# A change to a kernel

A Trainium2 kernel in Tile for eight cores. Each change is traced through the code before it is run; then its result is given, and at the end why.

## The inputs

From the reference program:

~~~python
kernel_name = 'mk_seq_preln_d1_jaxref_r4_cf9b87'
~~~

The reference program's inputs, by name, type and shape, before any split over the cores:

~~~text
L0_attn_input_tensor: bfloat16 [4, 1024, 256]
L0_attn_ln_gamma: bfloat16 [256]
L0_attn_ln_beta: bfloat16 [256]
L0_attn_W_in: bfloat16 [256, 1160]
L0_attn_b_in: bfloat16 [1160]
L0_attn_A_log: bfloat16 [8]
L0_attn_D_skip: bfloat16 [8]
L0_attn_dt_bias: bfloat16 [8]
L0_attn_W_out: bfloat16 [512, 256]
L0_attn_b_out: bfloat16 [256]
L0_ffn_Wr: bfloat16 [8, 256]
L0_ffn_br: bfloat16 [8]
L0_ffn_Wl1: bfloat16 [8, 256, 1024]
L0_ffn_bl1: bfloat16 [8, 1024]
L0_ffn_Wl2: bfloat16 [8, 512, 256]
L0_ffn_bl2: bfloat16 [8, 256]
L0_ffn_biases_N: bfloat16 [8]
~~~

## The kernel

This version passes the check below. Parts that the changes do not touch are left out, as marked.

~~~python
import concourse.bass as bass
from concourse import mybir
from concourse.libnrt import PhysicalAddress
from concourse.replica_groups import get_dma_mask_from_physical, logical_to_physical_core_id
F32 = mybir.dt.float32
BF = mybir.dt.bfloat16
ACT = mybir.ActivationFunctionType
OP = mybir.AluOpType
EPS = 1e-5
CAP = 64
NT = 4
ORDERED = {mybir.EngineType.PE, mybir.EngineType.Activation, mybir.EngineType.DVE, mybir.EngineType.Pool}
def input_shard_spec():
    return {"L0_attn_input_tensor": (("core_a", "core_b"), "hbm", None)}
def kernel(tc, ins, outs):
    nc = tc.nc
    V, S, G, PE = nc.vector, nc.scalar, nc.gpsimd, nc.tensor
    out = outs[0]
    x = ins["L0_attn_input_tensor"]
    W_in, W_out = ins["L0_attn_W_in"], ins["L0_attn_W_out"]
    Wl1, Wl2 = ins["L0_ffn_Wl1"], ins["L0_ffn_Wl2"]
    with (
        tc.sbuf_pool(name="const", bufs=1) as cp,
        tc.sbuf_pool(name="work", bufs=2) as wp,
        tc.psum_pool(name="ps", bufs=1) as pp,
    ):
        def ps_t():
            return pp.tile([128, 1024], BF, tag="pt", name="pt", bufs=2)
        def ps_m(shape=(128, 512)):
            return pp.tile(list(shape), F32, tag="mm", name="mm", bufs=6)
        x_sb = cp.tile([128, NT, 256], BF, name="x_sb")
# ... lines 32 to 34 left out
        w_in = cp.tile([128, 2, 1160], BF, name="w_in")
        w_inv = W_in[:, :].rearrange("(k p) n -> p k n", p=128)
        nc.scalar.dma_start(out=w_in[:, :, 512:1160], in_=w_inv[:, :, 512:1160])
        vec = cp.tile([4, 128], BF, name="vec")
        nc.sync.dma_start(out=vec[0:2, :], in_=ins["L0_attn_ln_gamma"][:].rearrange("(k p) -> k p", p=128))
        nc.sync.dma_start(out=vec[2:4, :], in_=ins["L0_attn_ln_beta"][:].rearrange("(k p) -> k p", p=128))
        srow = cp.tile([1, 32], BF, name="srow")
        nc.sync.dma_start(out=srow[:, 0:8], in_=ins["L0_attn_A_log"][:].unsqueeze(0))
        nc.sync.dma_start(out=srow[:, 8:16], in_=ins["L0_attn_D_skip"][:].unsqueeze(0))
        hp = cp.tile([128, 256], BF, name="hp")
        V.memset(hp[:], 0.0)
        ones = cp.tile([128, 512], BF, name="ones")
        V.memset(ones[:], 1.0)
        o128 = ones[:, 0:128]
        mhalf = cp.tile([128, 4], F32, name="mhalf")
        V.memset(mhalf[:], -0.5)
        one1 = cp.tile([128, 1], F32, name="one1")
        V.memset(one1[:], 0.0)
        brow = cp.tile([128, 1160], BF, name="brow")
        V.memset(brow[:], 0.0)
        nc.sync.dma_start(out=brow[0:1, :], in_=ins["L0_attn_b_in"][:].unsqueeze(0))
        nc.sync.dma_start(out=brow[1:2, 1152:1160], in_=ins["L0_attn_dt_bias"][:].unsqueeze(0))
        w_cc = cp.tile([128, 2, 128], BF, name="w_cc")
        b_cc = cp.tile([128, 128], BF, name="b_cc")
        V.memset(b_cc[:], 0.0)
        for g in range(2):
            nc.sync.dma_start(out=w_cc[:, :, g * 64 : (g + 1) * 64], in_=w_inv[:, :, 1088:1152])
            nc.sync.dma_start(out=b_cc[0:1, g * 64 : (g + 1) * 64], in_=ins["L0_attn_b_in"][1088:1152].unsqueeze(0))
        nc.sync.dma_start(out=w_in[:, :, 0:512], in_=w_inv[:, :, 0:512])
        w_out = cp.tile([128, 4, 256], BF, name="w_out")
        nc.sync.dma_start(out=w_out[:], in_=W_out[:, :].rearrange("(k p) n -> p k n", p=128))
        bl2 = cp.tile([8, 256], BF, name="bl2")
        nc.sync.dma_start(out=bl2[:], in_=ins["L0_ffn_bl2"][:, :])
        wl1 = cp.tile([128, 8, 2, 1024], BF, name="wl1")
        wl2 = cp.tile([128, 8, 4, 256], BF, name="wl2")
        def load_experts(q, part):
            if part & 1:
                nc.sync.dma_start(
                    out=wl1[:, 2 * q : 2 * q + 2, :, :],
                    in_=Wl1[2 * q : 2 * q + 2, :, :].rearrange("e (k p) n -> p e k n", p=128),
                )
            if part & 2:
                nc.sync.dma_start(
                    out=wl2[:, 2 * q : 2 * q + 2, :, :],
                    in_=Wl2[2 * q : 2 * q + 2, :, :].rearrange("e (k p) n -> p e k n", p=128),
                )
        vec2 = cp.tile([64, 128], BF, name="vec2")
        wr = cp.tile([8, 256], BF, name="wr")
        bo = cp.tile([128, 272], BF, name="bo")
# ... lines 84 to 91 left out
        ident = cp.tile([128, 128], BF, name="ident")
        triU = cp.tile([128, 128], BF, name="triU")
        triS = cp.tile([128, 128], BF, name="triS")
        m1 = cp.tile([128, 128], BF, name="m1")
        triX = cp.tile([128, 128, 8], BF, name="triX")
        iotaX = cp.tile([128, 64, 8], BF, name="iotaX")
        st = cp.tile([128, NT, 6], F32, name="st")
        mv = cp.tile([128, NT, 2], F32, name="mv")
        rv = cp.tile([128, NT], F32, name="rv")
        u = cp.tile([128, NT, 256], BF, name="u")
        nT = cp.tile([128, 2, 512], BF, name="nT")
        vcol = cp.tile([128, 4], F32, name="vcol")
        bc = cp.tile([128, 16], F32, name="bc")
        eA = cp.tile([128, 8], F32, name="eA")
        D_bc = cp.tile([128, 8], BF, name="D_bc")
        dmy = cp.tile([128, 1], F32, name="dmy")
        dt = cp.tile([128, NT, 8], F32, name="dt")
        a = cp.tile([128, NT, 8], BF, name="a")
        ecs = cp.tile([128, 152], F32, name="ecs")
        dtw = cp.tile([128, 2, NT, 8], F32, name="dtw")
        xwF = cp.tile([128, NT, 8, 64], BF, name="xwF")
        DI = cp.tile([128, 8, 128], BF, name="DI")
        xs = cp.tile([128, NT, 8, 64], BF, name="xs")
        xw = cp.tile([128, 3, 8, 64], BF, name="xw")
        dtx = cp.tile([128, NT, 8, 64], BF, name="dtx")
        Bt = cp.tile([128, NT, 64], BF, name="Bt")
        BT = cp.tile([64, 512], BF, name="BT")
        CT = cp.tile([128, 512], BF, name="CT")
        dec = cp.tile([128, NT, 4], F32, name="dec")
        pdec = cp.tile([128, NT, 4], F32, name="pdec")
        H = cp.tile([128, 3, 256], F32, name="H")
        hb = cp.tile([128, NT, 256], BF, name="hb")
        Fb = cp.tile([128, 256], BF, name="Fb")
        aU = cp.tile([128, NT, 128, 8], BF, name="aU")
        M = cp.tile([128, NT, 8, 128], BF, name="M")
        sz = cp.tile([128, NT, 512], BF, name="sz")
        r1 = cp.tile([128, NT], F32, name="r1")
        nm1 = cp.tile([128, NT], F32, name="nm1")
        base = cp.tile([128, NT, 256], F32, name="base")
        vcol2 = cp.tile([128, 64], F32, name="vcol2")
        wrT = cp.tile([128, 2, 16], BF, name="wrT")
        x1 = cp.tile([128, NT, 256], F32, name="x1")
        n2 = cp.tile([128, NT, 256], BF, name="n2")
        ga = [[cp.tile([128, 4, 512], BF, name=f"ga{hf}{j}") for j in range(2)] for hf in range(2)]
        def x2_of(c):
            return ga[c // 2][0][:, 0, c % 2 * 256 : c % 2 * 256 + 256]
        s2 = cp.tile([128, NT, 6], F32, name="s2")
        m2 = cp.tile([128, NT, 2], F32, name="m2")
        def spin(n, w=512):
            pw = ps_m()
            for _ in range(n):
                PE.matmul(pw[:, 0:w], lhsT=o128, rhs=ones[:, 0:w], start=True, stop=True)
        def spin_in(t, n):
            for _ in range(n):
                PE.matmul(t[:, 0:512], lhsT=o128, rhs=ones[:], start=True, stop=True)
        def tok(k, c):
            return nT[:, k, c * 128 : (c + 1) * 128]
        def proj(dst, c, lo, hi):
            PE.matmul(dst, lhsT=tok(0, c), rhs=w_in[:, 0, lo:hi], start=True, stop=False)
            PE.matmul(dst, lhsT=tok(1, c), rhs=w_in[:, 1, lo:hi], start=False, stop=False)
            PE.matmul(dst, lhsT=o128, rhs=brow[:, lo:hi], start=False, stop=True)
        def rows(t):
            return t.rearrange("p h d -> p (h d)")
        def route(logical, target):
            src, dst = logical_to_physical_core_id(logical), logical_to_physical_core_id(target)
            return PhysicalAddress.from_phys(dst), get_dma_mask_from_physical(src, dst)
# ... lines 158 to 161 left out
        ):
# ... lines 163 to 214 left out
            def x_proj(c):
                px[c] = ps_m()
                proj(px[c][:], c, 512, 1024)
# ... lines 218 to 241 left out
            S.activation(out=ecs[:], in_=pcs[:, 0:152], func=ACT.Exp)
            def ec(b, c):
                return ecs[:, 32 * b + 8 * c : 32 * b + 8 * c + 8]
            def a_tri(q, c):
                q.tensor_tensor(out=aU[:, c], in0=triX[:], in1=a[:, c, :].unsqueeze(1).to_broadcast([128, 128, 8]),
                                op=OP.mult)
# ... lines 248 to 251 left out
            def d_mats(c):
                Ls[c] = wp.tile([128, 8, 128], BF, name="L", bufs=4)
                for g in range(2):
                    pD = ps_m()
                    PE.matmul(pD[:], lhsT=m1[:], rhs=aU[:, c, 64 * g : 64 * g + 64, :].rearrange("p t h -> p (t h)"),
                              start=True, stop=True)
                    S.activation(out=Ls[c][:, :, 64 * g : 64 * g + 64], in_=pD[:].rearrange("p (t h) -> p h t", h=8),
                                 func=ACT.Exp)
# ... lines 260 to 265 left out
            def xw_final(c):
                V.tensor_tensor(out=xwF[:, c], in0=px[c][:].rearrange("p (h d) -> p h d", h=8),
                                in1=dtw[:, 0, c, :].unsqueeze(2).to_broadcast([128, 8, 64]), op=OP.mult)
            def xs_copy(c):
                S.copy(out=rows(xs[:, c]), in_=px[c][:])
            def xw_chunk(c):
                G.tensor_tensor(out=xw[:, c], in0=xs[:, c],
                                in1=dtw[:, 1, c, :].unsqueeze(2).to_broadcast([128, 8, 64]), op=OP.mult)
            def dtx_of(c):
                G.tensor_tensor(out=dtx[:, c], in0=xs[:, c],
                                in1=dt[:, c, :].unsqueeze(2).to_broadcast([128, 8, 64]), op=OP.mult)
# ... lines 277 to 286 left out
            for c in (1, 2, 3):
                for g in range(2):
                    ps = slice(64 * g, 64 * g + 64)
                    G.tensor_copy(out=pdec[ps, c], in_=ecs[ps, 120 + 8 * c + 4 * g : 124 + 8 * c + 4 * g])
            pF = ps_m()
            def final_state(c):
                for g in range(2):
                    PE.matmul(pF[64 * g : 64 * g + 64, 0:256], lhsT=Bt[:, c, :],
                              rhs=rows(xwF[:, c, 4 * g : 4 * g + 4, :]), start=(c == 0), stop=(c == 3))
            final_state(0)
            final_state(1)
            pB = ps_m()
            for k in range(2):
                PE.matmul(pB[0:64, :], lhsT=w_in[:, k, 1024:1088], rhs=nT[:, k, :], start=(k == 0), stop=False)
            PE.matmul(pB[0:64, :], lhsT=brow[:, 1024:1088], rhs=ones[:], start=False, stop=True)
            final_state(2)
            final_state(3)
            S.copy(out=Fb[:], in_=pF[:, 0:256])
            S.copy(out=BT[:], in_=pB[0:64, :])
            V.tensor_copy(out=dec[0:64], in_=ecs[0:64, 64:96].rearrange("p (c h) -> p c h", h=8)[:, :, 0:4])
            V.tensor_copy(out=dec[64:128], in_=ecs[64:128, 64:96].rearrange("p (c h) -> p c h", h=8)[:, :, 4:8])
            a_tri(V, 1)
            a_tri(V, 2)
            V.tensor_copy(out=wl1[0:1, 2:8:2, 0, 0:1], in_=Fb[0:1, 0:3].unsqueeze(2))
            V.tensor_copy(out=wl2[0:1, 0:8:2, 0, 0:1], in_=Fb[0:1, 0:4].unsqueeze(2))
            load_experts(0, 2)
            for q in (1, 2, 3):
                load_experts(q, 3)
            pC = ps_m()
            for k in range(2):
                PE.matmul(pC[:], lhsT=w_cc[:, k, :], rhs=nT[:, k, :], start=(k == 0), stop=False)
            PE.matmul(pC[:], lhsT=b_cc[:], rhs=ones[:], start=False, stop=True)
            S.copy(out=CT[:], in_=pC[:])
            Gms = {}
            def gram(c):
                cs = slice(c * 128, (c + 1) * 128)
                pG = ps_m()
                PE.matmul(pG[:, 0:128], lhsT=BT[:, cs], rhs=CT[0:64, cs], start=True, stop=True)
                Gms[c] = wp.tile([128, 128], BF, name="Gm", bufs=3)
                V.tensor_tensor(out=Gms[c][:], in0=pG[:, 0:128], in1=triU[:], op=OP.mult)
            def m_mul(q, c):
                q.tensor_tensor(out=M[:, c, :, :], in0=Ls[c][:],
                                in1=Gms[c][:].unsqueeze(1).to_broadcast([128, 8, 128]), op=OP.mult)
            def h4(t):
                return t.rearrange("p (h d) -> p h d", h=4)
            pSs = {}
            def state_mm(c):
                pSs[c] = ps_m()
                for g in range(2):
                    PE.matmul(pSs[c][64 * g : 64 * g + 64, 0:256], lhsT=Bt[:, c, :],
                              rhs=rows(xw[:, c, 4 * g : 4 * g + 4, :]), start=True, stop=True)
            def state(c):
                if c == 0:
                    V.tensor_copy(out=H[:, 0, :], in_=pSs[c][:, 0:256])
                else:
                    state_decay(V, c)
                    state_add(c)
            hds = {}
            def state_decay(q, c):
                hds[c] = wp.tile([128, 4, 64], F32, name="ht", bufs=5)
                q.tensor_tensor(out=hds[c][:], in0=h4(H[:, c - 1, :]),
                                in1=dec[:, c, :].unsqueeze(2).to_broadcast([128, 4, 64]), op=OP.mult)
            def state_add(c):
                V.tensor_tensor(out=H[:, c, :], in0=rows(hds[c][:]), in1=pSs[c][:, 0:256], op=OP.add)
            for arm in tc.SwitchCoreId([mybir.EngineType.Pool], n=128):
                if arm.logical % 2:
                    cc.wait_inc(cc.sems[4], route(arm.logical - 1, arm.logical)[1].bit_count(), acquire=[hp[:]])
                else:
                    pa, mask = route(arm.logical, arm.logical + 1)
                    cc.remote_dma(hp[:], Fb[:], remote_sem=cc.sems[4], pid=pa.pnc, routing_id=pa.rid,
                                  dma_engine_mask=mask)
            d_mats(1)
            xs_copy(3)
            state_mm(0)
            d_mats(2)
            gram(0)
            gram(1)
            d_mats(3)
            m_mul(V, 0)
            state(0)
            pz = {}
            def z_proj(c):
                pz[c] = ps_m()
                proj(pz[c][:], c, 0, 512)
            hts = {}
            def hp_decay(c):
                hts[c] = wp.tile([128, 4, 64], F32, name="ht", bufs=5)
                G.tensor_tensor(out=hts[c][:], in0=h4(hp[:]),
                                in1=pdec[:, c, :].unsqueeze(2).to_broadcast([128, 4, 64]), op=OP.mult)
            def make_hb(c, q=V):
                q.tensor_tensor(out=hb[:, c, :], in0=rows(hts[c][:]), in1=H[:, c - 1, :], op=OP.add)
            tis, py, ygs, yTs, pIs, pos_ = {}, {}, {}, {}, {}, {}
            def inter_mm(c):
                cs = slice(c * 128, (c + 1) * 128)
                pIs[c] = [ps_m(), ps_m()]
                for g in range(2):
                    ps = slice(64 * g, 64 * g + 64)
                    st_in = hb[ps, c, :] if c else hp[ps, :]
                    PE.matmul(pIs[c][g][:, 0:256], lhsT=CT[ps, cs], rhs=st_in, start=True, stop=True)
            def inter(c, groups=(0, 1)):
                if 0 in groups:
                    tis[c] = wp.tile([128, 8, 64], BF, name="ti", bufs=4)
                for g in groups:
                    V.tensor_tensor(out=tis[c][:, 4 * g : 4 * g + 4, :], in0=h4(pIs[c][g][:, 0:256]),
                                    in1=ec(0, c)[:, 4 * g : 4 * g + 4].unsqueeze(2).to_broadcast([128, 4, 64]),
                                    op=OP.mult)
            def skip_in(c):
                py[c] = ps_m()
                for h in range(8):
                    PE.matmul(py[c][:, h * 64 : (h + 1) * 64], lhsT=DI[:, h, :], rhs=xs[:, c, h, :], start=(h == 0),
                              stop=False)
            def y_in(c):
                if c not in py:
                    skip_in(c)
                for h in range(8):
                    PE.matmul(py[c][:, h * 64 : (h + 1) * 64], lhsT=M[:, c, h, :], rhs=dtx[:, c, h, :], start=False,
                              stop=False)
            def y_out(c):
                PE.matmul(py[c][:], lhsT=ident[:], rhs=rows(tis[c][:]), start=False, stop=True)
                ygs[c] = wp.tile([128, 512], BF, name="yg")
            def y_gate(c):
                V.tensor_tensor(out=ygs[c][:], in0=py[c][:], in1=sz[:, c, :], op=OP.mult)
            def t_stage(c):
                pt = ps_t()
                for k in range(4):
                    PE.transpose(pt[:, k * 128 : (k + 1) * 128], ygs[c][:, k * 128 : (k + 1) * 128], ident[:])
                yTs[c] = wp.tile([128, 4, 128], BF, name="yT")
                S.copy(out=yTs[c][:].rearrange("p k t -> p (k t)"), in_=pt[:, 0:512])
            def base_of(c):
                if c < 2:
                    S.activation(out=base[:, c, :], in_=x_sb[:, c, :], func=ACT.Identity, scale=r1[:, c : c + 1],
                                 bias=nm1[:, c : c + 1])
                else:
                    G.tensor_scalar(out=base[:, c, :], in0=x_sb[:, c, :], scalar1=r1[:, c : c + 1],
                                    scalar2=nm1[:, c : c + 1], op0=OP.mult, op1=OP.add)
            def z_gate(c):
                S.activation(out=sz[:, c, :], in_=pz[c][:], func=ACT.Silu)
            def o_stage(c):
                po = ps_m()
                for k in range(4):
                    PE.matmul(po[:, 0:256], lhsT=yTs[c][:, k, :], rhs=w_out[:, k, :], start=(k == 0), stop=False)
                PE.matmul(po[:, 0:256], lhsT=o128, rhs=bo[:, 0:256], start=False, stop=True)
                pos_[c] = po
            def x_stage(c):
                V.tensor_tensor(out=x1[:, c, :], in0=pos_[c][:, 0:256], in1=base[:, c, :], op=OP.add)
                V.bn_stats(out=s2[:, c, :], in_=x1[:, c, :])
            def aggr(c):
                V.bn_aggr(out=m2[:, c, :], in_=s2[:, c, :])
            rs = cp.tile([128, NT], F32, name="rs")
            n2T = cp.tile([128, NT, 2, 128], BF, name="n2T")
            mk = cp.tile([128, NT, 8], BF, name="mk")
            sc = cp.tile([128, NT, 8], F32, name="sc")
            pos = cp.tile([128, NT, 8], BF, name="pos")
            gw = cp.tile([128, NT, 8], BF, name="gw")
            P = cp.tile([128, NT, 64, 8], BF, name="P")
            PT = cp.tile([128, 2, 2, 8, 128], BF, name="PT")
            gT = cp.tile([8, 2, 2, 128], BF, name="gT")
            cnt = cp.tile([1, NT, 8], F32, name="cnt")
            top = cp.tile([1, 8], F32, name="top")
            over = cp.tile([1, 1], mybir.dt.int32, name="over")
            def r_stats(c):
                V.tensor_scalar(out=rs[:, c : c + 1], in0=m2[:, c, 1:2], scalar1=EPS, scalar2=None, op0=OP.add)
                G.tensor_tensor(out=rs[:, c : c + 1], in0=rs[:, c : c + 1], in1=mhalf[:, 0:1], op=OP.pow)
            def r_norm(c):
                V.tensor_scalar(out=n2[:, c, :], in0=x1[:, c, :], scalar1=m2[:, c, 0:1], scalar2=rs[:, c : c + 1],
                                op0=OP.subtract, op1=OP.mult)
            def r_trans(c, q=None):
                pt = ps_t()
                for k in range(2):
                    PE.transpose(pt[:, k * 128 : (k + 1) * 128], n2[:, c, k * 128 : (k + 1) * 128], ident[:])
                src = pt[:, 0:256].rearrange("p (k t) -> p k t", k=2)
                if q is S:
                    S.copy(out=n2T[:, c], in_=src)
                else:
                    V.tensor_copy(out=n2T[:, c], in_=src)
            def r_top(c):
                o = ps_m()[:, 0:16]
                PE.matmul(o, lhsT=o128, rhs=bo[:, 256:272], start=True, stop=False)
                for k in range(2):
                    PE.matmul(o, lhsT=n2T[:, c, k, :], rhs=wrT[:, k, :], start=False, stop=(k == 1))
                mx = wp.tile([128, 8], F32, name="mx")
                V.max(out=mx[:], in_=o[:, 8:16])
                V.tensor_tensor(out=mk[:, c, :], in0=o[:, 8:16], in1=mx[:, 1:2].to_broadcast([128, 8]), op=OP.is_ge)
                V.tensor_copy(out=sc[:, c, :], in_=o[:, 0:8])
            def r_rank(c):
                pk = ps_m()
                PE.matmul(pk[:, 0:8], lhsT=triS[:], rhs=mk[:, c, :], start=True, stop=True)
                PE.matmul(pk[:, 8:16], lhsT=o128, rhs=mk[:, c, :], start=True, stop=True)
                V.scalar_tensor_tensor(out=pos[:, c, :], in0=mk[:, c, :], scalar=-256.0, in1=pk[:, 0:8],
                                       op0=OP.mult, op1=OP.add)
                V.tensor_copy(out=cnt[:, c, :], in_=pk[0:1, 8:16])
            def count_over():
                V.max(out=top[:], in_=cnt[:].rearrange("p a b -> p (a b)"))
                V.tensor_scalar(out=over[:], in0=top[:, 0:1], scalar1=CAP + 0.5, scalar2=None, op0=OP.is_gt)
            def r_slots(c):
                V.tensor_tensor(out=P[:, c], in0=iotaX[:], in1=pos[:, c, :].unsqueeze(1).to_broadcast([128, 64, 8]),
                                op=OP.is_equal)
            def r_gates(c):
                ms = wp.tile([128, 8], F32, name="ms")
                sS = wp.tile([128, 1], F32, name="sS")
                th = wp.tile([128, 8], F32, name="th")
                V.scalar_tensor_tensor(out=ms[:], in0=sc[:, c, :], scalar=-0.5, in1=mk[:, c, :],
                                       op0=OP.mult, op1=OP.mult, accum_out=sS[:])
                S.activation(out=th[:], in_=sc[:, c, :], func=ACT.Tanh, bias=sS[:])
                V.tensor_scalar(out=th[:], in0=th[:], scalar1=0.5, scalar2=0.5, op0=OP.mult, op1=OP.add)
                V.tensor_tensor(out=gw[:, c, :], in0=th[:], in1=mk[:, c, :], op=OP.mult)
            def r_gather(c):
                hf, i = c // 2, c % 2
                if i == 0:
                    xgs[hf] = wp.tile([128, 8, 2, 2, 64], BF, name="xg")
                for k in range(2):
                    pg = pp.tile([128, 512], F32, tag="pt", name="pg", bufs=2) if hf else ps_m()
                    PE.matmul(pg[:], lhsT=n2[:, c, k * 128 : (k + 1) * 128], rhs=rows(P[:, c]), start=True, stop=True)
                    src = pg[:].rearrange("p (c e) -> p e c", e=8)
                    if k:
                        S.copy(out=xgs[hf][:, :, k, i, :], in_=src)
                    else:
                        V.tensor_copy(out=xgs[hf][:, :, k, i, :], in_=src)
            def r_pw(c):
                G.tensor_tensor(out=P[:, c], in0=P[:, c], in1=gw[:, c, :].unsqueeze(1).to_broadcast([128, 64, 8]),
                                op=OP.mult)
            def r_pt(hf):
                pt = ps_t()
                for i in range(2):
                    for e in range(8):
                        PE.transpose(pt[64 * i : 64 * i + 64, e * 128 : (e + 1) * 128], P[:, 2 * hf + i, :, e], ident[:])
                for i in range(2):
                    ps = slice(64 * i, 64 * i + 64)
                    S.copy(out=rows(PT[ps, hf, i]), in_=pt[ps, :])
            def r_gt(hf):
                pt = pp.tile([128, 1024], BF, tag="mm", name="gtp", bufs=6)
                for i in range(2):
                    PE.transpose(pt[0:8, i * 128 : (i + 1) * 128], gw[:, 2 * hf + i, :], ident[:])
                S.copy(out=gT[:, hf].rearrange("p i t -> p (i t)"), in_=pt[0:8, 0:256])
            ys, hTs, acc, xgs = {}, {}, {}, {}
            def up(hf, e):
                xe = xgs[hf][:, e].rearrange("p k i c -> p k (i c)")
                pa, pb = ps_m(), ps_m()
                for m in range(4):
                    for k in range(2):
                        PE.matmul(pa[:, m * 128 : (m + 1) * 128], lhsT=wl1[:, e, k, m * 128 : (m + 1) * 128],
                                  rhs=xe[:, k, :], start=(k == 0), stop=(k == 1))
                for m in range(4):
                    for k in range(2):
                        PE.matmul(pb[:, m * 128 : (m + 1) * 128],
                                  lhsT=wl1[:, e, k, 512 + m * 128 : 512 + (m + 1) * 128],
                                  rhs=xe[:, k, :], start=(k == 0), stop=(k == 1))
                hT = hTs[hf, e] = wp.tile([128, 4, 128], BF, name="hT")
                for m in range(4):
                    sa = wp.tile([128, 128], BF, name="sa", bufs=4)
                    j = e * 8 + m
                    S.activation(out=sa[:], in_=pa[:, m * 128 : (m + 1) * 128], func=ACT.Silu,
                                 bias=vcol2[:, j : j + 1])
                    V.scalar_tensor_tensor(out=hT[:, m, :], in0=pb[:, m * 128 : (m + 1) * 128],
                                           scalar=vcol2[:, j + 4 : j + 5], in1=sa[:], op0=OP.add, op1=OP.mult)
            def down(hf, e):
                p = pp.tile([128, 512], F32, tag="pt", name="pd", bufs=2)
                hT = hTs.pop((hf, e))
                for m in range(4):
                    PE.matmul(p[:, 0:256], lhsT=hT[:, m, :], rhs=wl2[:, e, m, :], start=(m == 0), stop=(m == 3))
                ys[hf, e] = wp.tile([128, 256], BF, name="ys", bufs=3)
                S.copy(out=ys[hf, e][:], in_=p[:, 0:256])
            def scat(hf, e):
                if e == 0:
                    acc[hf] = ps_m()
                    for i in range(2):
                        PE.matmul(acc[hf][:, i * 256 : i * 256 + 256], lhsT=gT[:, hf, i, :], rhs=bl2[:], start=(i == 0),
                                  stop=False)
                for i in range(2):
                    PE.matmul(acc[hf][:, i * 256 : i * 256 + 256], lhsT=PT[:, hf, i, e, :], rhs=ys[hf, e][:],
                              start=False, stop=(e == 7 and i == 1))
                if e == 7:
                    V.tensor_tensor(out=ga[hf][0][:, 0, :], in0=acc[hf][:],
                                    in1=x1[:, 2 * hf : 2 * hf + 2, :].rearrange("p c d -> p (c d)"), op=OP.add)
            def overflow():
                over_r = nc.values_load(over[:, :], min_val=0, max_val=1)
                with tc.If(over_r > 0):
                    iotaY = aU[:, 0, 0:64, :]
                    V.tensor_scalar(out=iotaY, in0=iotaX[:], scalar1=float(CAP), scalar2=None, op0=OP.add)
                    P2 = aU[:, 1].rearrange("p (i s) e -> p i s e", i=2)
                    xg2 = M[:, 0:2].rearrange("p a (z k) (i s) -> p (a z) k i s", k=2, i=2)
                    PT2 = M[:, 2]
                    hT2 = M[:, 3, 0:4, :]
                    sa2 = aU[:, 2, 0:64, :].rearrange("p t h -> p (t h)")
                    pt2 = aU[:, 2, 96:112, :].rearrange("p t h -> p (t h)")
                    ys2 = aU[:, 2, 64:96, :].rearrange("p t h -> p (t h)")
                    for hf in range(2):
                        dst = (lambda c: x1[:, c, :]) if hf else x2_of
                        for i in range(2):
                            c = 2 * hf + i
                            V.tensor_tensor(out=P2[:, i], in0=iotaY,
                                            in1=pos[:, c, :].unsqueeze(1).to_broadcast([128, 64, 8]),
                                            op=OP.is_equal)
                            for k in range(2):
                                pg = ps_m()
                                PE.matmul(pg[:], lhsT=n2[:, c, k * 128 : (k + 1) * 128], rhs=rows(P2[:, i]),
                                          start=True, stop=True)
                                V.tensor_copy(out=xg2[:, :, k, i, :], in_=pg[:].rearrange("p (c e) -> p e c", e=8))
                            V.tensor_tensor(out=P2[:, i], in0=P2[:, i],
                                            in1=gw[:, c, :].unsqueeze(1).to_broadcast([128, 64, 8]), op=OP.mult)
                        pt = ps_t()
                        for i in range(2):
                            for e in range(8):
                                PE.transpose(pt[64 * i : 64 * i + 64, e * 128 : (e + 1) * 128], P2[:, i, :, e], ident[:])
                        S.copy(out=PT2.rearrange("p e t -> p (e t)"), in_=pt[:])
                        with tc.For_i(0, 8, 1) as e:
                            pa, pb = ps_m(), ps_m()
                            for m in range(8):
                                for k in range(2):
                                    PE.matmul((pb if m > 3 else pa)[:, m % 4 * 128 : m % 4 * 128 + 128],
                                              lhsT=wl1[:, bass.ds(e, 1), k, m * 128 : (m + 1) * 128].rearrange("p a m -> p (a m)"),
                                              rhs=xg2[:, bass.ds(e, 1), k].rearrange("p a i s -> p (a i s)"),
                                              start=(k == 0), stop=(k == 1))
                            for m in range(4):
                                ms = slice(m * 128, (m + 1) * 128)
                                S.activation(out=sa2[:, ms], in_=pa[:, ms], func=ACT.Silu,
                                             bias=vcol2[:, bass.ds(e * 8 + m, 1)])
                                V.scalar_tensor_tensor(out=hT2[:, m, :], in0=pb[:, ms],
                                                       scalar=vcol2[:, bass.ds(e * 8 + m + 4, 1)],
                                                       in1=sa2[:, ms], op0=OP.add, op1=OP.mult)
                            p = ps_m()
                            for m in range(4):
                                PE.matmul(p[:, 0:256], lhsT=hT2[:, m, :],
                                          rhs=wl2[:, bass.ds(e, 1), m, :].rearrange("p a m -> p (a m)"), start=(m == 0),
                                          stop=(m == 3))
                            S.copy(out=ys2, in_=p[:, 0:256])
                            V.tensor_copy(out=pt2, in_=PT2[:, bass.ds(e, 1), :].rearrange("p a t -> p (a t)"))
                            for i in range(2):
                                ps = slice(64 * i, 64 * i + 64)
                                pa = ps_m()
                                PE.matmul(pa[:, 0:256], lhsT=pt2[ps, :],
                                          rhs=ys2[ps, :], start=True, stop=True)
                                V.tensor_tensor(out=dst(2 * hf + i), in0=pa[:, 0:256], in1=dst(2 * hf + i),
                                                op=OP.add)
            ov = out[:, :, :].rearrange("b s d -> (b s) d").rearrange("(r c p) d -> p r c d", r=8, p=128)
            def send(hf):
                for arm in tc.SwitchCoreId([mybir.EngineType.Pool, mybir.EngineType.SP], n=128):
                    r = arm.logical % 8
                    first = arm.logical - r
                    if r == 0:
                        for j in range(2):
                            n = sum(route(first + k, first)[1].bit_count() for k in range(max(4 * j, 1), 4 * j + 4))
                            cc.wait_inc(cc.sems[2 * hf + j], n, acquire=[ga[hf][j][:]])
                        for j in range(2):
                            gv = ga[hf][j][:].rearrange("p r (c d) -> p r c d", c=2)
                            for i in range(2):
                                nc.sync.dma_start(out=ov[:, 4 * j : 4 * j + 4, 2 * hf + i], in_=gv[:, :, i])
                    else:
                        pa, mask = route(arm.logical, first)
                        cc.remote_dma(ga[hf][r // 4][:, r % 4, :], ga[hf][0][:, 0, :], remote_sem=cc.sems[2 * hf + r // 4],
                                      pid=pa.pnc, routing_id=pa.rid, dma_engine_mask=mask)
            hp_decay(1)
            dtx_of(1)
            make_hb(1)
            m_mul(V, 1)
            inter_mm(0)
            y_in(0)
            z_proj(0)
            inter(0)
            inter_mm(1)
            xw_chunk(1)
            hp_decay(2)
            hp_decay(3)
            z_proj(1)
            y_in(1)
            inter(1)
            y_out(0)
            z_gate(0)
            z_gate(1)
            base_of(0)
            y_out(1)
            xw_chunk(2)
            dtx_of(2)
            y_gate(0)
            y_gate(1)
            state_mm(1)
            t_stage(0)
            z_proj(2)
            t_stage(1)
            base_of(1)
            o_stage(0)
            gram(2)
            m_mul(V, 2)
            x_stage(0)
            o_stage(1)
            z_gate(2)
            aggr(0)
            r_stats(0)
            x_stage(1)
            aggr(1)
            r_stats(1)
            pt = ps_t()
            PE.transpose(pt[:, 0:64], vec2[:, :], ident[0:64, 0:64])
            for k in range(2):
                PE.transpose(pt[:, 64 + k * 8 : 72 + k * 8], wr[:, k * 128 : (k + 1) * 128], ident[0:8, 0:8])
            z_proj(3)
            z_gate(3)
            dtx_of(3)
            base_of(2)
            base_of(3)
            state_decay(V, 1)
            r_norm(0)
            state_add(1)
            r_norm(1)
            V.tensor_copy(out=vcol2[:], in_=pt[:, 0:64])
            V.tensor_copy(out=wrT[:].rearrange("p k (b e) -> p k b e", b=2),
                          in_=pt[:, 64:80].rearrange("p (k e) -> p k e", k=2).unsqueeze(2).to_broadcast([128, 2, 2, 8]))
            r_trans(0, S)
            r_trans(1)
            gram(3)
            r_top(0)
            state_mm(2)
            r_top(1)
            r_rank(0)
            r_rank(1)
            make_hb(2)
            r_slots(0)
            r_slots(1)
            r_gather(0)
            r_gather(1)
            up(0, 0)
            m_mul(G, 3)
            r_gates(0)
            r_gates(1)
            r_pw(0)
            r_pw(1)
            state(2)
            make_hb(3)
            steps = [(hf, e) for hf in range(2) for e in range(8)]
            hooks = {0: lambda: (inter_mm(2), y_in(2), inter(2), y_out(2), y_gate(2), r_gt(0)),
                     1: lambda: (r_pt(0), inter_mm(3), y_in(3), inter(3), y_out(3), t_stage(2), y_gate(3)),
                     2: lambda: (o_stage(2), t_stage(3), x_stage(2), aggr(2), r_stats(2)),
                     3: lambda: (o_stage(3), r_norm(2), x_stage(3), aggr(3), r_stats(3)),
                     4: lambda: (r_trans(2), r_norm(3)),
                     5: lambda: (r_top(2), r_trans(3, S)),
                     6: lambda: (r_rank(2), r_top(3), r_slots(2)),
                     7: lambda: (r_rank(3), r_slots(3), r_gather(2), count_over(), r_gather(3), r_gates(2), r_gates(3), r_pw(2), r_pw(3)),
                     8: lambda: r_gt(1),
                     9: lambda: r_pt(1)}
            G.memset(PT[64:128, :, 0].rearrange("p h e t -> p h (e t)"), 0.0)
            G.memset(PT[0:64, :, 1].rearrange("p h e t -> p h (e t)"), 0.0)
            for n in range(18):
                if 0 < n < 16:
                    up(*steps[n])
                if n in hooks:
                    hooks[n]()
                if 1 <= n < 17:
                    down(*steps[n - 1])
                if n >= 2:
                    scat(*steps[n - 2])
                if n == 9:
                    overflow()
                    send(0)
            send(1)
~~~

## The check

Each version is built for the chip and then run in the instruction-level simulator with its race detector on. The run must end, and the outputs must be finite and agree with the reference within bounds. A version can fail by a data race, a semaphore race, a deadlock, NaN or inf, wrong values, a read of memory that it has not written, or a refusal by the build. The simulator fills memory that was never written with NaN and refuses most reads of bytes that still belong to an earlier tile. Tile gives a tile its slot at its first write; tiles of one tag take their slots in the order in which the code first writes them, while other ready work may be reordered; a deadlock over slots is found when the kernel is built. The race detector takes semaphore waits and drains, with what follows from them, as order. Queue order serves between TensorE's matmuls and transposes, except in the row-tile case below; on another engine it does not order a compute instruction's write after an earlier compute instruction's read, whatever the distance. It also counts as data races, when nothing orders them, two engines on one PSUM bank and 32-partition quadrant, reads included; two matmuls from different row tiles of one tiling mode into one bank and quadrant; and two Pool instructions in which different Q7 cores both read or both write the same 16 partitions, the cores being counted from each operand's start partition. A wait on an engine's compute instruction covers its earlier compute instructions. Most reads of SBUF or PSUM bytes last written under another tensor's name are refused, padding included.

## Change 1, to the kernel above

~~~diff
--- before.py
+++ after.py
@@ -43,6 +43,8 @@
         nc.sync.dma_start(out=srow[:, 8:16], in_=ins["L0_attn_D_skip"][:].unsqueeze(0))
         hp = cp.tile([128, 256], BF, name="hp")
         V.memset(hp[:], 0.0)
+        PT = cp.tile([128, 2, 2, 8, 128], BF, name="PT")
+        G.memset(PT[64:128, :, 0].rearrange("p h e t -> p h (e t)"), 0.0)
         ones = cp.tile([128, 512], BF, name="ones")
         V.memset(ones[:], 1.0)
         o128 = ones[:, 0:128]
@@ -317,16 +319,25 @@
                 PE.matmul(pC[:], lhsT=w_cc[:, k, :], rhs=nT[:, k, :], start=(k == 0), stop=False)
             PE.matmul(pC[:], lhsT=b_cc[:], rhs=ones[:], start=False, stop=True)
             S.copy(out=CT[:], in_=pC[:])
+            pz = {}
+            def z_proj(c):
+                pz[c] = ps_m()
+                proj(pz[c][:], c, 0, 512)
             Gms = {}
-            def gram(c):
-                cs = slice(c * 128, (c + 1) * 128)
+            def gram2(c):
                 pG = ps_m()
-                PE.matmul(pG[:, 0:128], lhsT=BT[:, cs], rhs=CT[0:64, cs], start=True, stop=True)
-                Gms[c] = wp.tile([128, 128], BF, name="Gm", bufs=3)
-                V.tensor_tensor(out=Gms[c][:], in0=pG[:, 0:128], in1=triU[:], op=OP.mult)
+                for j in range(2):
+                    cs = slice((c + j) * 128, (c + j + 1) * 128)
+                    PE.matmul(pG[:, j * 128 : j * 128 + 128], lhsT=BT[:, cs], rhs=CT[0:64, cs], start=(j == 0),
+                              stop=(j == 1))
+                g2 = wp.tile([128, 2, 128], BF, name="Gm")
+                V.tensor_tensor(out=g2[:], in0=pG[:, 0:256].rearrange("p (j t) -> p j t", j=2),
+                                in1=triU[:].unsqueeze(1).to_broadcast([128, 2, 128]), op=OP.mult)
+                for j in range(2):
+                    Gms[c + j] = g2[:, j, :]
             def m_mul(q, c):
                 q.tensor_tensor(out=M[:, c, :, :], in0=Ls[c][:],
-                                in1=Gms[c][:].unsqueeze(1).to_broadcast([128, 8, 128]), op=OP.mult)
+                                in1=Gms[c].unsqueeze(1).to_broadcast([128, 8, 128]), op=OP.mult)
             def h4(t):
                 return t.rearrange("p (h d) -> p h d", h=4)
             pSs = {}
@@ -356,18 +367,13 @@
                     cc.remote_dma(hp[:], Fb[:], remote_sem=cc.sems[4], pid=pa.pnc, routing_id=pa.rid,
                                   dma_engine_mask=mask)
             d_mats(1)
-            xs_copy(3)
             state_mm(0)
             d_mats(2)
-            gram(0)
-            gram(1)
+            gram2(0)
+            z_proj(0)
             d_mats(3)
             m_mul(V, 0)
             state(0)
-            pz = {}
-            def z_proj(c):
-                pz[c] = ps_m()
-                proj(pz[c][:], c, 0, 512)
             hts = {}
             def hp_decay(c):
                 hts[c] = wp.tile([128, 4, 64], F32, name="ht", bufs=5)
@@ -378,18 +384,16 @@
             tis, py, ygs, yTs, pIs, pos_ = {}, {}, {}, {}, {}, {}
             def inter_mm(c):
                 cs = slice(c * 128, (c + 1) * 128)
-                pIs[c] = [ps_m(), ps_m()]
+                pIs[c] = ps_m()
                 for g in range(2):
                     ps = slice(64 * g, 64 * g + 64)
                     st_in = hb[ps, c, :] if c else hp[ps, :]
-                    PE.matmul(pIs[c][g][:, 0:256], lhsT=CT[ps, cs], rhs=st_in, start=True, stop=True)
-            def inter(c, groups=(0, 1)):
-                if 0 in groups:
-                    tis[c] = wp.tile([128, 8, 64], BF, name="ti", bufs=4)
-                for g in groups:
-                    V.tensor_tensor(out=tis[c][:, 4 * g : 4 * g + 4, :], in0=h4(pIs[c][g][:, 0:256]),
-                                    in1=ec(0, c)[:, 4 * g : 4 * g + 4].unsqueeze(2).to_broadcast([128, 4, 64]),
-                                    op=OP.mult)
+                    PE.matmul(pIs[c][:, g * 256 : g * 256 + 256], lhsT=CT[ps, cs], rhs=st_in, start=(g == 0),
+                              stop=(g == 1))
+            def inter(c):
+                tis[c] = wp.tile([128, 8, 64], BF, name="ti", bufs=4)
+                V.tensor_tensor(out=tis[c][:], in0=pIs[c][:].rearrange("p (h d) -> p h d", h=8),
+                                in1=ec(0, c).unsqueeze(2).to_broadcast([128, 8, 64]), op=OP.mult)
             def skip_in(c):
                 py[c] = ps_m()
                 for h in range(8):
@@ -427,8 +431,9 @@
                     PE.matmul(po[:, 0:256], lhsT=yTs[c][:, k, :], rhs=w_out[:, k, :], start=(k == 0), stop=False)
                 PE.matmul(po[:, 0:256], lhsT=o128, rhs=bo[:, 0:256], start=False, stop=True)
                 pos_[c] = po
-            def x_stage(c):
+            def x_add(c):
                 V.tensor_tensor(out=x1[:, c, :], in0=pos_[c][:, 0:256], in1=base[:, c, :], op=OP.add)
+            def bn(c):
                 V.bn_stats(out=s2[:, c, :], in_=x1[:, c, :])
             def aggr(c):
                 V.bn_aggr(out=m2[:, c, :], in_=s2[:, c, :])
@@ -439,9 +444,8 @@
             pos = cp.tile([128, NT, 8], BF, name="pos")
             gw = cp.tile([128, NT, 8], BF, name="gw")
             P = cp.tile([128, NT, 64, 8], BF, name="P")
-            PT = cp.tile([128, 2, 2, 8, 128], BF, name="PT")
             gT = cp.tile([8, 2, 2, 128], BF, name="gT")
-            cnt = cp.tile([1, NT, 8], F32, name="cnt")
+            cnt = cp.tile([1, 32], F32, name="cnt")
             top = cp.tile([1, 8], F32, name="top")
             over = cp.tile([1, 1], mybir.dt.int32, name="over")
             def r_stats(c):
@@ -471,23 +475,30 @@
             def r_rank(c):
                 pk = ps_m()
                 PE.matmul(pk[:, 0:8], lhsT=triS[:], rhs=mk[:, c, :], start=True, stop=True)
-                PE.matmul(pk[:, 8:16], lhsT=o128, rhs=mk[:, c, :], start=True, stop=True)
                 V.scalar_tensor_tensor(out=pos[:, c, :], in0=mk[:, c, :], scalar=-256.0, in1=pk[:, 0:8],
                                        op0=OP.mult, op1=OP.add)
-                V.tensor_copy(out=cnt[:, c, :], in_=pk[0:1, 8:16])
-            def count_over():
-                V.max(out=top[:], in_=cnt[:].rearrange("p a b -> p (a b)"))
+            def counts(hf):
+                pk = ps_m()
+                PE.matmul(pk[:, 0:16], lhsT=o128, rhs=mk[:, 2 * hf : 2 * hf + 2, :].rearrange("p c e -> p (c e)"),
+                          start=True, stop=True)
+                V.tensor_copy(out=cnt[:, 16 * hf : 16 * hf + 16], in_=pk[0:1, 0:16])
+                if hf == 0:
+                    return
+                V.max(out=top[:], in_=cnt[:])
                 V.tensor_scalar(out=over[:], in0=top[:, 0:1], scalar1=CAP + 0.5, scalar2=None, op0=OP.is_gt)
             def r_slots(c):
                 V.tensor_tensor(out=P[:, c], in0=iotaX[:], in1=pos[:, c, :].unsqueeze(1).to_broadcast([128, 64, 8]),
                                 op=OP.is_equal)
-            def r_gates(c):
+            ths = {}
+            def gates_in(c):
                 ms = wp.tile([128, 8], F32, name="ms")
                 sS = wp.tile([128, 1], F32, name="sS")
-                th = wp.tile([128, 8], F32, name="th")
+                ths[c] = wp.tile([128, 8], F32, name="th")
                 V.scalar_tensor_tensor(out=ms[:], in0=sc[:, c, :], scalar=-0.5, in1=mk[:, c, :],
                                        op0=OP.mult, op1=OP.mult, accum_out=sS[:])
-                S.activation(out=th[:], in_=sc[:, c, :], func=ACT.Tanh, bias=sS[:])
+                S.activation(out=ths[c][:], in_=sc[:, c, :], func=ACT.Tanh, bias=sS[:])
+            def gates_out(c):
+                th = ths[c]
                 V.tensor_scalar(out=th[:], in0=th[:], scalar1=0.5, scalar2=0.5, op0=OP.mult, op1=OP.add)
                 V.tensor_tensor(out=gw[:, c, :], in0=th[:], in1=mk[:, c, :], op=OP.mult)
             def r_gather(c):
@@ -495,7 +506,7 @@
                 if i == 0:
                     xgs[hf] = wp.tile([128, 8, 2, 2, 64], BF, name="xg")
                 for k in range(2):
-                    pg = pp.tile([128, 512], F32, tag="pt", name="pg", bufs=2) if hf else ps_m()
+                    pg = pp.tile([128, 512], F32, tag="pt", name="pg", bufs=2)
                     PE.matmul(pg[:], lhsT=n2[:, c, k * 128 : (k + 1) * 128], rhs=rows(P[:, c]), start=True, stop=True)
                     src = pg[:].rearrange("p (c e) -> p e c", e=8)
                     if k:
@@ -505,14 +516,13 @@
             def r_pw(c):
                 G.tensor_tensor(out=P[:, c], in0=P[:, c], in1=gw[:, c, :].unsqueeze(1).to_broadcast([128, 64, 8]),
                                 op=OP.mult)
-            def r_pt(hf):
+            def r_pt(c):
+                hf, i = c // 2, c % 2
+                ps = slice(64 * i, 64 * i + 64)
                 pt = ps_t()
-                for i in range(2):
-                    for e in range(8):
-                        PE.transpose(pt[64 * i : 64 * i + 64, e * 128 : (e + 1) * 128], P[:, 2 * hf + i, :, e], ident[:])
-                for i in range(2):
-                    ps = slice(64 * i, 64 * i + 64)
-                    S.copy(out=rows(PT[ps, hf, i]), in_=pt[ps, :])
+                for e in range(8):
+                    PE.transpose(pt[ps, e * 128 : (e + 1) * 128], P[:, c, :, e], ident[:])
+                S.copy(out=rows(PT[ps, hf, i]), in_=pt[ps, :])
             def r_gt(hf):
                 pt = pp.tile([128, 1024], BF, tag="mm", name="gtp", bufs=6)
                 for i in range(2):
@@ -641,99 +651,111 @@
             m_mul(V, 1)
             inter_mm(0)
             y_in(0)
-            z_proj(0)
+            z_proj(1)
             inter(0)
             inter_mm(1)
             xw_chunk(1)
             hp_decay(2)
             hp_decay(3)
-            z_proj(1)
+            y_out(0)
             y_in(1)
             inter(1)
-            y_out(0)
             z_gate(0)
             z_gate(1)
+            gram2(2)
+            y_out(1)
+            xs_copy(3)
             base_of(0)
-            y_out(1)
             xw_chunk(2)
             dtx_of(2)
             y_gate(0)
             y_gate(1)
             state_mm(1)
             t_stage(0)
-            z_proj(2)
+            m_mul(V, 2)
             t_stage(1)
             base_of(1)
             o_stage(0)
-            gram(2)
-            m_mul(V, 2)
-            x_stage(0)
+            dtx_of(3)
+            base_of(2)
+            base_of(3)
+            G.memset(PT[0:64, :, 1].rearrange("p h e t -> p h (e t)"), 0.0)
+            x_add(0)
             o_stage(1)
-            z_gate(2)
-            aggr(0)
-            r_stats(0)
-            x_stage(1)
-            aggr(1)
-            r_stats(1)
             pt = ps_t()
             PE.transpose(pt[:, 0:64], vec2[:, :], ident[0:64, 0:64])
             for k in range(2):
                 PE.transpose(pt[:, 64 + k * 8 : 72 + k * 8], wr[:, k * 128 : (k + 1) * 128], ident[0:8, 0:8])
+            bn(0)
+            x_add(1)
+            aggr(0)
+            r_stats(0)
+            bn(1)
+            aggr(1)
+            r_stats(1)
+            z_proj(2)
+            z_gate(2)
             z_proj(3)
             z_gate(3)
-            dtx_of(3)
-            base_of(2)
-            base_of(3)
+            r_norm(0)
             state_decay(V, 1)
-            r_norm(0)
+            r_norm(1)
+            r_trans(0, S)
             state_add(1)
-            r_norm(1)
+            state_mm(2)
+            r_trans(1)
             V.tensor_copy(out=vcol2[:], in_=pt[:, 0:64])
             V.tensor_copy(out=wrT[:].rearrange("p k (b e) -> p k b e", b=2),
                           in_=pt[:, 64:80].rearrange("p (k e) -> p k e", k=2).unsqueeze(2).to_broadcast([128, 2, 2, 8]))
-            r_trans(0, S)
-            r_trans(1)
-            gram(3)
             r_top(0)
-            state_mm(2)
+            spin(1)
             r_top(1)
             r_rank(0)
+            r_slots(0)
+            spin(1)
             r_rank(1)
+            r_gather(0)
+            r_slots(1)
+            r_gather(1)
+            gates_in(0)
+            gates_in(1)
+            up(0, 0)
             make_hb(2)
-            r_slots(0)
-            r_slots(1)
-            r_gather(0)
-            r_gather(1)
-            up(0, 0)
-            m_mul(G, 3)
-            r_gates(0)
-            r_gates(1)
+            gates_out(0)
+            gates_out(1)
             r_pw(0)
             r_pw(1)
-            state(2)
-            make_hb(3)
+            m_mul(G, 3)
+            counts(0)
             steps = [(hf, e) for hf in range(2) for e in range(8)]
-            hooks = {0: lambda: (inter_mm(2), y_in(2), inter(2), y_out(2), y_gate(2), r_gt(0)),
-                     1: lambda: (r_pt(0), inter_mm(3), y_in(3), inter(3), y_out(3), t_stage(2), y_gate(3)),
-                     2: lambda: (o_stage(2), t_stage(3), x_stage(2), aggr(2), r_stats(2)),
-                     3: lambda: (o_stage(3), r_norm(2), x_stage(3), aggr(3), r_stats(3)),
-                     4: lambda: (r_trans(2), r_norm(3)),
-                     5: lambda: (r_top(2), r_trans(3, S)),
-                     6: lambda: (r_rank(2), r_top(3), r_slots(2)),
-                     7: lambda: (r_rank(3), r_slots(3), r_gather(2), count_over(), r_gather(3), r_gates(2), r_gates(3), r_pw(2), r_pw(3)),
-                     8: lambda: r_gt(1),
-                     9: lambda: r_pt(1)}
-            G.memset(PT[64:128, :, 0].rearrange("p h e t -> p h (e t)"), 0.0)
-            G.memset(PT[0:64, :, 1].rearrange("p h e t -> p h (e t)"), 0.0)
+            hooks = {(0, 0): lambda: (inter_mm(2), y_in(2), inter(2)),
+                     (1, 0): lambda: (y_out(2), state(2), make_hb(3), r_pt(0), y_gate(2)),
+                     (1, 1): lambda: r_pt(1),
+                     (2, 0): lambda: (t_stage(2), inter_mm(3), y_in(3), inter(3), r_gt(0)),
+                     (2, 1): lambda: (o_stage(2), x_add(2), bn(2), aggr(2), r_stats(2)),
+                     (3, 0): lambda: (y_out(3), y_gate(3), r_norm(2)),
+                     (3, 1): lambda: (t_stage(3), r_trans(2)),
+                     (4, 0): lambda: (o_stage(3), r_top(2), x_add(3), bn(3), aggr(3), r_stats(3)),
+                     (4, 1): lambda: (r_rank(2), r_slots(2)),
+                     (5, 0): lambda: r_norm(3),
+                     (5, 1): lambda: (r_trans(3), r_gather(2)),
+                     (6, 0): lambda: r_top(3),
+                     (6, 1): lambda: (r_rank(3), r_slots(3), counts(1)),
+                     (7, 0): lambda: (r_gather(3), gates_in(2), gates_in(3)),
+                     (8, 0): lambda: (gates_out(2), gates_out(3), r_pw(2), r_pw(3)),
+                     (9, 0): lambda: (r_gt(1), r_pt(2)),
+                     (9, 1): lambda: r_pt(3)}
             for n in range(18):
                 if 0 < n < 16:
                     up(*steps[n])
-                if n in hooks:
-                    hooks[n]()
+                if (n, 0) in hooks:
+                    hooks[n, 0]()
                 if 1 <= n < 17:
                     down(*steps[n - 1])
                 if n >= 2:
                     scat(*steps[n - 2])
+                if (n, 1) in hooks:
+                    hooks[n, 1]()
                 if n == 9:
                     overflow()
                     send(0)
~~~

### Trace

1. Hunks in order.
 - PT's `cp.tile` and the first `G.memset(PT[64:128, :, 0]...)` move to the top.
 - `z_proj` is defined earlier. `gram` becomes `gram2`: two chunks in one "mm" bank, and one "Gm" tile [128,2,128] with the pool's 2 bufs instead of [128,128] with 3. `m_mul` indexes `Gms[c]` directly.
 - `xs_copy(3)` moves later; `z_proj(0)` comes earlier.
 - `inter_mm` puts both groups in one "mm" tile, columns 0:256 and 256:512. `inter` becomes one VectorE op over 512 columns.
 - `x_stage` splits into `x_add` and `bn`.
 - `cnt` becomes [1,32]; `r_rank` loses its count matmul; `counts(hf)` is new. `r_gates` splits into `gates_in` and `gates_out`.
 - `r_gather` always uses tag "pt"; `r_pt` works per chunk.
 - The main order and the hooks (now two per step) are rearranged, with two `spin(1)` calls added.

2. PT. The early memset writes partitions 64:128 of half i=0. The later `G.memset(PT[0:64, :, 1]...)` writes partitions 0:64 of i=1. `r_pt(c)` writes `PT[ps, hf, i]`: partitions 0:64 for i=0 and 64:128 for i=1. Is every byte that `scat` reads written? Its lhsT `PT[:, hf, i, e, :]` takes 128 partitions: for i=0, 0:64 from `r_pt` and 64:128 from the memset; for i=1 the reverse. All are covered under one name. `r_pt(0)` at (1,0) and `r_pt(1)` at (1,1) precede `scat(0,0)` at n=2; `r_pt(2)` and `r_pt(3)` at n=9 precede `scat(1,0)` at n=10.

3. `gram2`. `pG[:, 0:128]` gets j=0 with `start=True`, then `pG[:, 128:256]` gets j=1 with `start=False`. Is the second product added to stale data? The Trainium skill's PSUM page says that `first_mm` clears the bits of the whole 2 KiB bank on the written quadrants, and a matmul without it overwrites where the bit is clear. Columns 128:256 are clear, so j=1 overwrites. Both operands use partitions 0:64 (`BT[:, cs]`, `CT[0:64, cs]`), hence one row tile, where queue order serves. The VectorE product reads PSUM once and `triU` from SBUF, which is legal. Only two `g2` tiles exist, so two slots suffice, and `g2[:, j, :]` is a [128,128] view as `m_mul` expects. Bytes per partition go from 3×256 to 2×512, a growth of 256.

4. `inter_mm`, by hand for c=0. `pIs[0] = ps_m()` is [128,512] F32, 2048 bytes, one bank.
 - g=0: `lhsT=CT[0:64, 0:128]`, `rhs=hp[0:64, :]`, K=64 starting at partition 0, output `pIs[0][:, 0:256]`, partitions 0:128, `start=True`.
 - g=1: `lhsT=CT[64:128, 0:128]`, `rhs=hp[64:128, :]`, K=64 starting at partition 64, output `pIs[0][:, 256:512]`, partitions 0:128, `start=False`.
 The bits alone would work out: g=0 clears the bank and g=1 overwrites columns 256:512. The row position, however, follows from where the operands start in SBUF, so these are row tiles 0 and 64 of the 64-row mode. Both write all four quadrants of one bank.

5. Does anything order the two matmuls of step 4? The old text had `pIs[c] = [ps_m(), ps_m()]`, two live tiles and so two banks; that is the separation removed. Between the two new matmuls stands only the Python loop: same engine, no intermediate reader, no semaphore wait. Tile gives two TensorE instructions queue order only, and queue order does not serve across row tiles. The skill's PSUM page records that two TensorE writes from different row tiles of one tiling mode into one bank × quadrant raise the collision error at 4 or more fp32 columns per matmul; here there are 256. Disjoint columns do not help, since the unit is bank × quadrant. The middle and last trips (c=1, 2, 3) have the same shape with `hb[ps, c, :]`. Finding: a PSUM conflict in all four calls, on every schedule.

6. Do other new packings share the defect? `state_mm` and `final_state` put g on output partitions (`pF[64 * g : ...]`) with K=128: column tiles, different quadrants. `r_pt` transposes with K=128 into `pt[ps, ...]`. `counts` is one matmul. None of them crosses row tiles.

7. Could the build stop first on slots? "mm" has 6.
 - `px[3]` now lives until `xs_copy(3)`, an S copy that reads only `px[3]`.
 - `pz[0]` is freed by `z_gate(0)`, which reads only its projection. `pIs[0]` is freed by `inter(0)`. `py[0]` needs `y_out(0)`, `inter(0)` and `sz`, all from earlier "mm" tiles.
 - `pSs[2]` is held from before `r_top(0)` to `state(2)` at (1,0). That needs H[:,1], and so `pSs[1]` through `state_add(1)`, which is earlier. No release waits for a later "mm" tile.
 - "pt" has 2: the `vec2` tile is followed by `r_trans(0, S)` and `r_trans(1)` before its VectorE copies in the text. Those copies read only the transposes already issued, and `r_trans(0)`'s tile is freed by its S copy. No cycle is visible.
 - "ht" has 5 and receives hts 1–3 and hds 1–2, which is five.

8. Counts. `counts(0)` writes `cnt[:, 0:16]` after `r_rank(0)` and `r_rank(1)`; `counts(1)` at (6,1) writes 16:32 after `r_top(3)` at (6,0). Then `V.max` reads 32 written values, and `over` is ready before `overflow()` at n=9.

9. Gates. "th" has two slots: `ths[0]` and `ths[1]` are consumed by `gates_out` before `gates_in(2)` at (7,0). `r_pw(2)` at (8,0) follows `r_gather(2)` at (5,1) and `r_gather(3)` at (7,0), so P is gathered before it is weighted. `state(2)` and `make_hb(3)` at (1,0) precede `inter_mm(3)` at (2,0), and `make_hb(2)` precedes `inter_mm(2)`. This chain holds.

10. Weighing. Steps 2, 3 and 6 to 9 give no failure in the printed lines. Step 5 is certain and is met at the first `inter_mm(0)`: two row tiles write one bank and quadrant with no order that counts. The forecast is that the version builds and the detector reports a data race on `pIs[0]`.

Verdict before the run: it fails with a data race (chance of passing: 4 in 100).

### Result

The version failed with a data race.

~~~text
concourse.bass_interp.WorkerRaceCondition: Worker process crashed during simulation: 3 (exit code 1), 5 (exit code 1), 7 (exit code 1), 8 (exit code 1)
Worker 3 raised bass_rust.PsumBankConflict: PSUM bank conflict (core 2): PE WRITE(mm_566) and the earlier PE WRITE(mm_566) both use PSUM bank 3, partitions 0-31, and nothing orders them: the earlier instruction is PE instruction #190 and engine PE is only synchronized with PE instructions through #178. PSUM collision: two Tensor Engine matmuls from different row tiles (stationary operands at SBUF partitions 0 and 64, tiling mode 64x128) write the same PSUM bank quadrant (partitions 0-127 and 0-127) without ordering. The PE array runs different row tiles of one tiling mode concurrently; on trn2 [cut]
Prior Instruction I-567 :  PE Matmult wait:S[Activation_88]>=20 out=[dt.float32@mm_566_set:[[512, 128], [1, 256]]] in=[dt.bfloat16@hp_114_set:[[256, 64], [1, 256]], dt.bfloat16@CT_180_set:[[512, 64], [1, 128]]] start_tensor_calc=True stop_tensor_calc=False tile_size=(64, 128) tile_position=(0, 0) ldweights=False  layer=timed_kernel
Current Instruction I-568 :  PE Matmult out=[dt.float32@mm_566_set+256:[[512, 128], [1, 256]]] in=[dt.bfloat16@hp_114_set+16384:[[256, 64], [1, 256]], dt.bfloat16@CT_180_set+32768:[[512, 64], [1, 128]]] start_tensor_calc=False stop_tensor_calc=True tile_size=(64, 128) tile_position=(64, 0) ldweights=False  update:S[PE_88]+=2 layer=timed_kernel
Prior Instruction Traceback:
File "kernel.py", line 652, in kernel
inter_mm(0)
File "kernel.py", line 391, in inter_mm
PE.matmul(pIs[c][:, g * 256 : g * 256 + 256], lhsT=CT[ps, cs], rhs=st_in, start=(g == 0),
~~~

## Trying a fix

Steps 4 and 5 found this fault. Both writes in worker 3's message are to mm_566 in PSUM bank 3: I-567 at tile_position (0, 0) and I-568, at element 256, at (64, 0). A repair needs one bank per row tile.

~~~diff
--- before.py
+++ after.py
@@ -385,14 +385,15 @@
             def inter_mm(c):
                 cs = slice(c * 128, (c + 1) * 128)
-                pIs[c] = ps_m()
+                pIs[c] = [ps_m(), ps_m()]
                 for g in range(2):
                     ps = slice(64 * g, 64 * g + 64)
                     st_in = hb[ps, c, :] if c else hp[ps, :]
-                    PE.matmul(pIs[c][:, g * 256 : g * 256 + 256], lhsT=CT[ps, cs], rhs=st_in, start=(g == 0),
-                              stop=(g == 1))
+                    PE.matmul(pIs[c][g][:, 0:256], lhsT=CT[ps, cs], rhs=st_in, start=True, stop=True)
             def inter(c):
                 tis[c] = wp.tile([128, 8, 64], BF, name="ti", bufs=4)
-                V.tensor_tensor(out=tis[c][:], in0=pIs[c][:].rearrange("p (h d) -> p h d", h=8),
-                                in1=ec(0, c).unsqueeze(2).to_broadcast([128, 8, 64]), op=OP.mult)
+                for g in range(2):
+                    V.tensor_tensor(out=tis[c][:, 4 * g : 4 * g + 4, :], in0=h4(pIs[c][g][:, 0:256]),
+                                    in1=ec(0, c)[:, 4 * g : 4 * g + 4].unsqueeze(2).to_broadcast([128, 4, 64]),
+                                    op=OP.mult)
             def skip_in(c):
                 py[c] = ps_m()
@@ -659,6 +660,6 @@
             hp_decay(3)
             y_out(0)
+            inter(1)
             y_in(1)
-            inter(1)
             z_gate(0)
             z_gate(1)
~~~

Each row tile writes its own live bank, so the conflict is gone for all four chunks. The risk is the six "mm" slots: with px[3], pz[0], pz[1] and py[0] held, the pair for chunk 1 fills them, and py[1] would be a seventh. inter(1), now written before y_in(1), frees two. Later text stays below six. A fault that the early stop hid, perhaps in the new hooks or left-out lines, remains possible, but none is visible. Chance of passing: 84 in 100.

The patched version passed the check.

The pass confirms that one bank per row tile removes the conflict in all four calls; the patched version was not run on a chip. This cures the fault and gives up the shared bank and the single VectorE product; the other packings stay. The statement before the run that a repair needs one bank per row tile is too strict: the rule forbids unordered writes to one bank and quadrant, so an order between the two matmuls that counts, such as a semaphore wait, would also serve. The swap of `inter(1)` and `y_in(1)` changes no engine's order: `inter(1)` has only VectorE products and `y_in(1)` only TensorE matmuls. An earlier `xs_copy(3)` would free a slot.

## Why change 1 failed

The deciding rule is the PSUM page's: row tiles of one tiling mode must not write one bank and quadrant unordered, and TensorE's queue order does not order them. Two live tiles in `pIs[c]` protected these lines before the change. A chip is exposed too: the page records error 1004 at 4 or more fp32 columns per matmul; this kernel on a chip is not run.

The trace in hindsight. The forecast was right, and by the true cause: steps 4 and 5 hold and decided the case. One sentence of step 7 is too wide: "No release waits for a later "mm" tile" does not hold for `acc[hf]`, which is first written in `scat(hf, 0)` and freed in `scat(hf, 7)`, after the later "mm" tiles of `up(hf, 3)` to `up(hf, 7)`. It holds one slot of six meanwhile, as it did before the change, so the verdict is untouched.

The result settles step 7's doubt: the version got through the build into simulation, so no slot deadlock was found. The patched version keeps `gram2`, the `PT` split, `counts` and the gates order, which closes steps 2, 3, 6, 8 and 9 in the simulator only. The failing run's message reports only the first call, `inter_mm(0)`; the later ones, c=1 to 3, were not reached in a report, and the same patch separates their banks.

To carry over. When a change packs two matmuls into one PSUM bank, compare the SBUF start partitions of their operands: K=64 slices at 0 and 64 are different row tiles, so disjoint columns and queue order do not make the shared bank safe.
